# A change to a kernel

A Trainium2 kernel in raw Bass. Each change is traced through the code before it is run; then its result is given, and at the end why.

## The inputs

The reference program's inputs, by name, type and shape:

~~~text
L0_attn_x: float32 [8, 1024, 256]
L0_attn_W_attn: float32 [768, 256]
L0_attn_b_attn: float32 [768]
L0_attn_W_proj: float32 [256, 256]
L0_attn_b_proj: float32 [256]
L0_attn_rel_emb: float32 [32, 16]
L0_ffn_in_proj_w: float32 [768, 256]
L0_ffn_in_proj_b: float32 [768]
L0_ffn_out_proj_w: float32 [256, 256]
L0_ffn_out_proj_b: float32 [256]
L0_ffn_ln1_g: float32 [256]
L0_ffn_ln1_b: float32 [256]
L0_ffn_ln2_g: float32 [256]
L0_ffn_ln2_b: float32 [256]
L0_ffn_wg: float32 [256, 8]
L0_ffn_w1: float32 [8, 256, 1024]
L0_ffn_b1: float32 [8, 1024]
L0_ffn_w2: float32 [8, 1024, 256]
L0_ffn_b2: float32 [8, 256]
~~~

## The kernel

This version passes the check below. Parts that the changes do not touch are left out, as marked.

~~~python
from contextlib import ExitStack
import numpy as np
import concourse.bass as bass
from concourse import mybir
F32 = mybir.dt.float32
BF16 = mybir.dt.bfloat16
I32 = mybir.dt.int32
U32 = mybir.dt.uint32
ALU = mybir.AluOpType
ACT = mybir.ActivationFunctionType
AX = mybir.AxisListType
P = 128
B, T, C = 8, 1024, 256
S = B * T
KB = C // P
TILES = S // P
GT = 4
GW = GT * P
NG = TILES // GT
EPS = 1e-5
FH = 4
FD = C // FH
NE = 8
# ... lines 24 to 27 left out
HG = 4
# ... lines 29 to 39 left out
class Core:
    def __init__(self, nc, ctx):
        self.nc, self.ctx = nc, ctx
        self.ps = ctx.enter_context(nc.psum_tensor("banks", [P, 8, 512], F32))
        self.indirect = [ctx.enter_context(nc.semaphore(f"indirect{i}")) for i in range(16)]
    def keep(self, name, shape, dt=F32):
        return self.ctx.enter_context(self.nc.sbuf_tensor(name, shape, dt))
class Phase(ExitStack):
    def __init__(self, core, name):
        super().__init__()
        self.core, self.name, self.sems = core, name, []
    def sb(self, name, shape, dt=F32):
        return self.enter_context(self.core.nc.sbuf_tensor(f"{self.name}_{name}", shape, dt))
    def sem(self, name):
        sem = self.enter_context(self.core.nc.semaphore(f"{self.name}_{name}"))
        self.sems.append(sem)
        return sem
# ... lines 57 to 60 left out
        for sem in self.sems:
            self.core.nc.gpsimd.sem_clear(sem)
        self.core.nc.all_engine_barrier()
def wait_apart(eng, sem, value):
    eng.wait_ge(sem, value)
    if not isinstance(value, int):
        eng.nop(nofuse=True)
def row_bcast(ap_1d, n):
    return bass.AP(tensor=ap_1d.tensor, offset=ap_1d.offset, ap=[[0, P], [1, n]])
def groups(eng, count, lo, hi, body):
    for g in range(lo):
        body(g, g % 2)
    with eng.Fori(lo // 2, (count - hi) // 2) as it:
        for u in range(2):
            body(it * 2 + u, u)
    for g in range(count - hi, count):
        body(g, g % 2)
def under(g, k):
    return isinstance(g, int) and g < k
def over(ap, count, at):
    return ap.unsqueeze(at).to_broadcast(list(ap.shape[:at]) + [count] + list(ap.shape[at:]))
def prepare(core, d, relrow, neard, neardT, w12d, b12d):
    nc = core.nc
    FB = FF // P
    core.ident = core.keep("ident", [P, P])
    core.identb = core.keep("identb", [P, P], BF16)
    core.mask = core.keep("mask", [P, 4 * P], BF16)
    core.before = core.keep("before", [P, P])
    core.ones = core.keep("ones", [P, P])
    core.winT = core.keep("winT", [P, KB, 3 * C])
    core.woutT = core.keep("woutT", [P, KB, C])
    core.wattnT = core.keep("wattnT", [P, KB, 3 * C])
    core.wprojT = core.keep("wprojT", [P, KB, C])
    core.wg = core.keep("wg", [P, KB, NE])
    core.rows = {k: core.keep("row_" + k, [P, C]) for k in
                 ("ffn_v", "ffn_out", "ln1_g", "ln1_b", "ln2_g", "ln2_b", "attn_v", "proj")}
    core.ffn_qk_b = core.keep("ffn_qk_b", [P, 4])
    core.attn_qk_b = core.keep("attn_qk_b", [P, 4])
    core.mhalf = core.keep("mhalf", [P, GT])
    core.gatew = core.keep("gatew", [P, 2 * KB, 32])
    core.gate_in, core.gate_row = core.keep("gate_in", [P, 1]), core.keep("gate_row", [P, NE])
    core.fourth = core.keep("fourth", [P, 2 * NE])
    starts = bucket_starts()
    order = [(b, s) for b, s in enumerate(starts) if s is not None]
    with Phase(core, "const") as ph:
# ... lines 106 to 116 left out
        w12 = ph.sb("w12", [P, KB, NE * C])
        b12 = ph.sb("b12", [P, NE * C])
# ... lines 119 to 131 left out
        s_pool, s_dve, s_ident, s_tps, s_tsb, s_linesb = (
# ... lines 133 to 207 left out
        def _(dve):
# ... lines 209 to 220 left out
            for j, (b, lo) in enumerate(order):
                hi = order[j + 1][1] if j + 1 < len(order) else 2 * P
                w, at = hi - lo, 2 * P - hi
                while w:
                    step = min(w, P)
                    nc.vector.tensor_scalar(line[:, 0, at:at + step], zero[:, 0:step], rel[:, b:b + 1], None, ALU.add)
                    at, w = at + step, w - step
                w, at = hi - lo + (hi == 2 * P), P - 1 + lo
                while w:
                    step = min(w, P)
                    nc.vector.tensor_scalar(line[:, 1, at:at + step], zero[:, 0:step], rel[:, b:b + 1], None, ALU.add)
                    at, w = at + step, w - step
# ... lines 233 to 241 left out
            link(nc.vector.tensor_scalar(core.rows["ln2_g"][:, :], core.rows["ln2_g"][:, :], 0.5, None, ALU.mult))
# ... lines 243 to 287 left out
        def _(pe):
# ... lines 289 to 300 left out
            def turn(e):
                pe.wait_ge(s_ew[e % WB], e // WB * 32 + 32)
                for q in range(4):
                    if e:
                        pe.wait_ge(s_etsb, e * 4 - 3 + q)
                    for fb in range(2 * q, 2 * q + 2):
                        for k in range(KB):
                            at = (fb % 2 * KB + k) * P
# ... lines 309 to 342 left out
def ffn_attention(core, name, x, rows, logits, first):
# ... lines 344 to 346 left out
    with Phase(core, name) as ph:
# ... lines 348 to 350 left out
        xT = ph.sb("xT", [P, 2, KB, GW])
# ... lines 352 to 357 left out
        res = ph.sb("res", [P, GT, C])
# ... lines 359 to 380 left out
        bank = [core.ps[:, i, :] for i in range(8)]
# ... lines 382 to 394 left out
            def body(n, u):
                if not under(n, 2):
                    sp.wait_ge(s_xres, n - 1)
                    sp.wait_ge(s_xTps, 2 * n - 2)
                sp.dma_start(xin[:, u, :, :].rearrange("p t c -> p (t c)"),
                             xg[:, bass.ds(n * GT * C, GT * C)]).then_inc(s_load[u], 16)
                if not under(n, 1):
                    ahead(n - 1, 1 - u)
                if not under(n, 4):
                    store(n - 4, u)
# ... lines 405 to 613 left out
        def _(act):
            def exps(n, t):
# ... lines 616 to 618 left out
                for h in range(FH):
                    ins = nc.scalar.activation(prob[:, t % 2, h, :], bank[SC[t % 2]][:, h * P:(h + 1) * P], ACT.Exp,
                                               bias=negm[:, t % 2, h:h + 1], scale=1.0,
# ... lines 622 to 626 left out
            def xT_out(n, u, k):
                act.wait_ge(s_xTps, 2 * n + k + 1)
                if not under(n, 2):
                    act.wait_ge(s_gx, n - 1)
                    act.wait_ge(s_qkps, 4 * n - 4)
                    act.wait_ge(s_vps, 2 * n - 2)
                nc.scalar.copy(xT[:, u, k, :], bank[TR]).then_inc(s_xTsb, 1)
            def lgT_out(n):
# ... lines 635 to 637 left out
                nc.scalar.activation(lgT[:, :], bank[LG][:, 0:GW // 2], ACT.Identity, bias=core.gate_in[:, :], scale=1.0).then_inc(s_lgT, 1)
            def k_out(n, u, j):
                act.wait_ge(s_qkps, 4 * n + QK_ORDER.index(j) + 1)
                if not under(n, 2):
                    act.wait_ge(s_sps, 4 * n - 4)
                for a in range(2):
                    r = slice(a * FD, (a + 1) * FD)
                    ins = nc.scalar.activation(kT[r, u, 2 * (j - 2) + a, :], bank[QK][r, :], ACT.Identity,
                                               bias=core.ffn_qk_b[r, j:j + 1], scale=1.0)
# ... lines 647 to 654 left out
            if first:
                act.wait_ge(s_back, 1)
                nc.scalar.copy(wback[:, :, :].rearrange("p k c -> p (k c)"), bank[PT]).then_inc(s_wback, 1)
# ... lines 658 to 703 left out
        def _(dve):
            def x_stats(n, u):
# ... lines 706 to 714 left out
                nc.vector.tensor_scalar(xve[:, :], xmv[:, :, 1], EPS, None, ALU.add).then_inc(s_xve, 1)
# ... lines 716 to 722 left out
            def y_stats(n):
# ... lines 724 to 732 left out
                nc.vector.tensor_scalar(yve[:, :], ymv[:, :, 1], EPS, None, ALU.add).then_inc(s_yve, 1)
# ... lines 734 to 745 left out
            def normalise(n, t):
                dve.wait_ge(s_exp, 4 * n + t + 1)
                nc.vector.reciprocal(rinv[:, t % 2, :], rsum[:, t % 2, :]).then_inc(s_rinv, 1)
                dve.wait_ge(s_rinv, 4 * n + t + 1)
                for h in range(FH):
                    ins = nc.vector.tensor_scalar(prob[:, t % 2, h, :], prob[:, t % 2, h, :], rinv[:, t % 2, h:h + 1], None,
                                                  ALU.mult)
                ins.then_inc(s_pn, 1)
# ... lines 754 to 758 left out
            def q_out(n, u, j):
                dve.wait_ge(s_qkps, 4 * n + QK_ORDER.index(j) + 1)
                if not under(n, 2):
                    dve.wait_ge(s_sps, 4 * n - 4)
                nc.vector.tensor_scalar(qT[:, u, j, :], bank[QK], core.ffn_qk_b[:, j:j + 1], FD ** -0.5,
                                        ALU.add, ALU.mult).then_inc(s_qsb, 1)
            def v_out(n, u, h):
# ... lines 766 to 768 left out
                nc.vector.tensor_tensor(vv[:, u, 2 * h:2 * h + 2, :], bank[VY].rearrange("p (t c) -> p t c", t=2),
                                        over(core.rows["ffn_v"][:, :], 2, 1), ALU.add).then_inc(s_vsb, 1)
# ... lines 771 to 775 left out
            def logits_out(n):
                dve.wait_ge(s_lgtr, n + 1)
                dve.wait_ge(s_yrs, n + 1)
                for t in range(GT):
                    at = GW // 2 + (t % 2 * 2 + t // 2) * NE
# ... lines 781 to 785 left out
            def gate_weights():
# ... lines 787 to 795 left out
                for i in range(2):
                    for k in range(KB):
                        nc.vector.tensor_scalar(gh[:, k, i * NE:(i + 1) * NE], core.wg[:, k, :], cols[:, 2 * i + k:2 * i + k + 1],
                                                None, ALU.mult).then_inc(s_gh, 1)
# ... lines 800 to 861 left out
        def _(pool):
# ... lines 863 to 870 left out
            def y_scale(n, u):
                pool.wait_ge(s_yn, n + 1)
                nc.gpsimd.tensor_tensor(y1[:, u, :, :], y1[:, u, :, :], over(core.rows["ln1_g"][:, :], GT, 1),
                                        ALU.mult).then_inc(s_ymul, 1)
# ... lines 875 to 884 left out
            def x_ahead(n, u):
# ... lines 886 to 888 left out
                nc.gpsimd.tensor_tensor(xb[:, u, :, :], xin[:, u, :, :], over(core.rows["ln2_b"][:, :], GT, 1),
# ... lines 890 to 896 left out
            def body(n, u):
                prev, nxt, nxt2 = exist(n)
                if prev:
                    y_rstd(n - 1)
                if nxt2:
                    x_ahead(n + 2, u)
                    x_rstd(n + 2)
                if prev:
                    y_scale(n - 1, 1 - u)
                if nxt2:
                    x_bias(n + 2, u)
                if prev:
                    y_shift(n - 1, 1 - u)
            groups(pool, NG, 4, 2, body)
# ... lines 911 to 927 stand in the diff
        ei = tile("ei", NE, dt=I32)
        rowtot = tile("rowtot", NE + 1)
        base = tile("base", NE + 1)
        s_dve, s_iota, s_dif, s_ex, s_rt, s_base, s_drt, s_dbase = (ph.sem(x) for x in (
            "dve", "iota", "dif", "ex", "rt", "base", "drt", "dbase"))
        slot, bcol, acol = (tile(n, TILES, dt=I32) for n in ("slot", "bcol", "acol"))
        bf, af, number = (tile(n, TILES) for n in ("bf", "af", "number"))
# ... lines 935 to 942 stand in the diff
            "ib", "ni", "onb", "ona", "onm", "ong", "hot", "invps", "inv"))
# ... lines 944 to 962 stand in the diff
            sp.dma_start(w12[:, :, :].rearrange("p k c -> p (k c)"), w12d).then_inc(s_w, 16)
            sp.dma_start(b12[:, :], b12d).then_inc(s_w, 16)
        @block.gpsimd
        def _(pool):
            nc.gpsimd.iota(ei[:, :], pattern=[[1, NE]], base=0, channel_multiplier=0).then_inc(s_iota, 1)
            nc.gpsimd.iota(ib[:, :], pattern=[[1, P]], base=0, channel_multiplier=0).then_inc(s_ib, 1)
# ... lines 969 to 1041 stand in the diff
            nc.tensor.matmul(bank[0][:, 0:NE], core.before[:, :], rowtot[:, 0:NE], start=True, stop=True)
            nc.tensor.matmul(bank[1][:, 0:NE], core.ones[:, :], rowtot[:, 0:NE], start=True, stop=True).then_inc(s_base, 1)
            pe.wait_ge(s_drt, 1)
# ... lines 1045 to 1051 stand in the diff
                                          start=(i == 0), stop=(i == TILES - 1))
                mm.then_inc(s_hot if q < TILES // CT - 1 else s_invps, 1)
            pe.wait_ge(s_w, 32)
# ... lines 1055 to 1089 stand in the diff
            def link(ins):
                n[0] += 1
                ins.then_inc(s_dve, 1)
                dve.wait_ge(s_dve, n[0])
            V = nc.vector
            link(V.tensor_reduce(mx[:, :], logits[:, :, :], AX.X, ALU.max))
            V.tensor_tensor(dif[:, :, :], logits[:, :, :], over(mx[:, :], NE, 2), ALU.subtract).then_inc(s_dif, 1)
            dve.wait_ge(s_iota, 1)
            link(V.tensor_copy(eidx[:, :], ei[:, :]))
            link(V.tensor_scalar(ebase[:, :], eidx[:, :], float(CAP), None, ALU.mult))
            link(V.memset(onest[:, :], 1.0))
            dve.wait_ge(s_dif, 1)
            link(V.tensor_scalar(cand[:, :, :], dif[:, :, :], 0.0, -float(NE), ALU.is_ge, ALU.mult))
            link(V.tensor_tensor(cand[:, :, :], cand[:, :, :], over(eidx[:, :], TILES, 1), ALU.add))
            link(V.tensor_reduce(first[:, :], cand[:, :, :], AX.X, ALU.min))
            link(V.tensor_scalar(first[:, :], first[:, :], float(NE), None, ALU.add))
            link(V.tensor_tensor(hot[:, :, :], over(first[:, :], NE, 1), over(eidx[:, :], TILES, 2), ALU.is_equal))
            for e in range(NE):
                V.tensor_tensor_scan(scan[:, e, :], onest[:, :], hot[:, e, :], 0.0, ALU.mult, ALU.add)
            link(V.memset(t2[:, :], 0.0))
            V.tensor_copy(rowtot[:, 0:NE], scan[:, :, TILES - 1]).then_inc(s_rt, 1)
# ... lines 1111 to 1120 left out
            V.tensor_copy(rowtot[:, NE:NE + 1], dscan[:, TILES - 1:TILES]).then_inc(s_drt, 1)
# ... lines 1122 to 1138 left out
            link(V.tensor_reduce(t2[:, :], a3[:, :, :].rearrange("p e t -> p t e"), AX.X, ALU.add))
            link(V.tensor_tensor(t2[:, :], t2[:, :], rank[:, :], ALU.add))
            link(V.tensor_tensor(t2[:, :], t2[:, :], drop[:, :], ALU.mult))
            link(V.scalar_tensor_tensor(out=t3[:, :], in0=first[:, :], scalar=float(CAP), in1=loc[:, :],
                                        op0=ALU.mult, op1=ALU.add))
            link(V.tensor_tensor(t3[:, :], t3[:, :], keep[:, :], ALU.mult))
# ... lines 1145 to 1154 left out
            for q in range(TILES // CT):
                u, at = q % 2, slice(q * CT, (q + 1) * CT)
                if q >= 2:
                    dve.wait_ge(s_hot, q - 1)
                V.tensor_tensor(ona[:, u, :, TILES:2 * TILES], over(af[:, at], TILES, 2),
                                over(ib_f[:, 0:TILES], CT, 1), ALU.is_equal).then_inc(s_ona, 1)
                V.tensor_tensor(onb[:, u, :, :], over(bf[:, at], P, 2), over(ib_f[:, :], CT, 1),
                                ALU.is_equal).then_inc(s_onb, 1)
# ... lines 1163 to 1215 stand in the diff
    nc = core.nc
    rows = x.rearrange("(g t p) c -> g p t c", p=P, t=GT)
    with Phase(core, "qkv") as ph:
        xin = ph.sb("xin", [P, 2, GT, C])
        xT = ph.sb("xT", [P, 2, KB, GW])
        f = ph.sb("f", [P, 4, GW])
        part = ph.sb("part", [P, 4, 3, GW], BF16)
        xst, xmv, xve, xrs = ph.sb("xst", [P, GT, 6]), ph.sb("xmv", [P, GT, 2]), ph.sb("xve", [P, GT]), ph.sb("xrs", [P, GT])
        s_load = [ph.sem("load0"), ph.sem("load1")]
        s_store = [ph.sem(f"store{j}") for j in range(4)]
        (s_xst, s_xmv, s_xve, s_xrs, s_xn, s_tps, s_tsb0, s_tsb1, s_qkps, s_f, s_hi, s_r, s_mid, s_lo, s_vps, s_vsb) = (
            ph.sem(x) for x in ("xst", "xmv", "xve", "xrs", "xn", "tps", "tsb0", "tsb1", "qkps", "f", "hi", "r",
                                "mid", "lo", "vps", "vsb"))
        bank = [core.ps[:, i, :] for i in range(8)]
        QK, V = (2, 3, 6, 7), (4, 5)
        def exist(n):
            return not isinstance(n, int) or n < NG - 1, not isinstance(n, int) or n < NG - 2
        block = ph.block()
        @block.sync
        def _(sp):
# ... lines 1236 to 1242 left out
            def body(n, u):
                if exist(n)[1]:
                    load(n + 2, u)
                for j in range(4):
                    sp.wait_ge(s_lo, 4 * n + j + 1)
                    dst = (qd, kd)[j // 2][bass.ds((n - u) * P + (j % 2) * P, P), :, u * GW:(u + 1) * GW]
                    sp.dma_start(dst, part[:, j, :, :]).then_inc(s_store[j], 16)
# ... lines 1250 to 1254 left out
            def transposes(n, u):
                pe.wait_ge(s_xn, n + 1)
                if not under(n, 1):
                    pe.wait_ge(s_tsb0, n)
                    pe.wait_ge(s_tsb1, n)
                for k in range(KB):
                    for t in range(GT):
                        mm = nc.tensor.transpose(bank[k][:, t * P:(t + 1) * P], xin[:, u, t, k * P:(k + 1) * P],
                                                 core.ident[:, :])
                    mm.then_inc(s_tps, 1)
# ... lines 1265 to 1288 left out
        def _(act):
            def xT_out(n, u):
                act.wait_ge(s_tps, 2 * n + 1)
                nc.scalar.copy(xT[:, u, 0, :], bank[0]).then_inc(s_tsb0, 1)
            def high(n, j):
# ... lines 1294 to 1296 left out
                nc.scalar.copy(part[:, j, 0, :], f[:, j, :]).then_inc(s_hi, 1)
            def middle(n, j):
                act.wait_ge(s_r, 4 * n + j + 1)
                nc.scalar.copy(part[:, j, 1, :], f[:, j, :]).then_inc(s_mid, 1)
            xT_out(0, 0)
            def body(n, u):
                high(n, 0)
                high(n, 1)
                middle(n, 0)
                if exist(n)[0]:
                    xT_out(n + 1, 1 - u)
                high(n, 2)
                middle(n, 1)
                high(n, 3)
                middle(n, 2)
                middle(n, 3)
            groups(act, NG, 2, 2, body)
        @block.vector
        def _(dve):
            def x_stats(n, u):
# ... lines 1317 to 1325 left out
                nc.vector.tensor_scalar(xve[:, :], xmv[:, :, 1], EPS, None, ALU.add).then_inc(s_xve, 1)
# ... lines 1327 to 1332 left out
            def value(n, j):
# ... lines 1334 to 1336 left out
                nc.vector.tensor_scalar(f[:, j, :], bank[QK[j]], core.attn_qk_b[:, j:j + 1],
                                        -(AD ** -0.5) if j < 2 else 1.0, ALU.add, ALU.mult).then_inc(s_f, 1)
            def rest(n, j):
                dve.wait_ge(s_hi, 4 * n + j + 1)
                nc.vector.tensor_tensor(f[:, j, :], f[:, j, :], part[:, j, 0, :], ALU.subtract).then_inc(s_r, 1)
            def xT_out(n, u):
                dve.wait_ge(s_tps, 2 * n + 2)
                nc.vector.tensor_copy(xT[:, u, 1, :], bank[1]).then_inc(s_tsb1, 1)
# ... lines 1345 to 1376 left out
        def _(pool):
# ... lines 1378 to 1382 left out
            def body(n, u):
                for j in range(4):
                    pool.wait_ge(s_mid, 4 * n + j + 1)
                    nc.gpsimd.tensor_tensor(part[:, j, 2, :], f[:, j, :], part[:, j, 1, :], ALU.subtract).then_inc(s_lo, 1)
                if exist(n)[1]:
                    x_rstd(n + 2)
# ... lines 1389 to 1415 left out
def attention_core(core, qd, kd, neard, neardT, lowd, vall):
# ... lines 1417 to 1452 left out
    with Phase(core, "attn") as ph:
        qst = ph.sb("qst", [KROWS, 3, 2, HG, HW], BF16)
        kst = ph.sb("kst", [KROWS, 3, HG, T], BF16)
        bias = ph.sb("bias", [P, HG, T])
# ... lines 1457 to 1465 left out
        s_load = [ph.sem(f"load{i}") for i in range(3)]
        s_bT = [ph.sem(f"bT{i}") for i in range(3)]
        s_near = [ph.sem(f"near{hh}") for hh in range(HG)]
        s_part = [ph.sem("part0"), ph.sem("part1")]
        s_lowd = [ph.sem("lowd0"), ph.sem("lowd1")]
        s_row = [ph.sem("row0"), ph.sem("row1")]
        s_fin = [ph.sem("fin0"), ph.sem("fin1")]
        (s_vz, s_one, s_vb, s_bz, s_lz, s_S, s_low, s_lowT, s_chain, s_ST, s_exp, s_PV, s_Osb, s_Y, s_rinv,
         s_marked, s_seed) = (
            ph.sem(x) for x in ("vz", "one", "vb", "bz", "lz", "S", "low", "lowT", "chain", "ST", "exp", "PV", "Osb",
# ... lines 1476 to 1484 left out
        def last(n):
            return isinstance(n, int) and n == NU - 1
        block = ph.block()
        @block.sync
        def _(sp):
# ... lines 1490 to 1511 left out
            def rows(n, u, half):
# ... lines 1513 to 1527 left out
            def body(n, u):
                if not (isinstance(n, int) and n + 2 >= NU):
                    load(n + 2, (u + 2) % 3)
                if not last(n):
                    rows(*after(n, u), 0)
                if not (isinstance(n, int) and n + 2 >= NU):
                    near(n + 2)
                if not last(n):
                    rows(*after(n, u), 1)
            triples(sp, NU, 3, 2, body)
        @block.tensor
        def _(pe):
# ... lines 1540 to 1561 left out
            def tile(n, u, t):
# ... lines 1563 to 1571 left out
                at = 0
# ... lines 1573 to 1579 left out
            def weigh_v(n, u, g):
# ... lines 1581 to 1587 left out
                for i in range(TILES_OF[g]):
                    at = 0
# ... lines 1590 to 1613 left out
            def body(n, u):
                for t in range(NT):
                    tile(n, u, t)
                    for k, (kind, x, at) in enumerate(SEQ):
                        if at == t and kind == "step" and not last(n):
                            free(n, k)
                            scores(*after(n, u), x, k)
                    if t in PV_AT:
                        weigh_v(n, u, PV_AT[t])
                    if t == 1 and not under(n, 1):
                        weigh_v(*before(n, u), NGR - 1)
                    for k, (kind, x, at) in enumerate(SEQ):
                        if at == t and kind == "turn" and not (x == 1 and under(n, 1)):
                            free(n, k)
                            turn_back(n - x, x, k)
            triples(pe, NU, 3, 2, body)
            weigh_v(NU - 1, (NU - 1) % 3, NGR - 1)
            pe.wait_ge(s_fin[0], NU)
            pe.wait_ge(s_fin[1], NU - 1)
            turn_back(NU - 1, 1, 0)
        @block.scalar
        def _(act):
            def seed(n, u, t):
                pieces = TILE[t][4]
                if t == 0:
                    act.wait_ge(s_bT[u], (n - u) * 64 // 3 + 64 if isinstance(n, int) else (n - u) // 3 * 64 + 64)
# ... lines 1640 to 1642 left out
                if all(near_block(*p[1:3]) for p in pieces):
                    nc.scalar.copy(tbank[t % 3].rearrange("p (a c) -> p a c", a=2), over(near[:, 0:2 * P], 2, 1)
                                   ).then_inc(s_seed, 1)
                else:
                    nc.scalar.copy(tbank[t % 3][:, 3 * P:4 * P], bias[:, 0, 0:P])
                    nc.scalar.copy(tbank[t % 3][:, 0:3 * P], near).then_inc(s_seed, 1)
# ... lines 1649 to 1661 left out
            def copy_o(n, half):
# ... lines 1663 to 1665 left out
                nc.scalar.copy(oT[:, :], obank).then_inc(s_Osb, 1)
            def body(n, u):
                for t in range(NT):
                    exps(n, u, t)
                    if t == COPY_AT[0]:
                        copy_o(n, 0)
                    if t == COPY_AT[1] and not under(n, 1):
                        copy_o(n - 1, 1)
# ... lines 1674 to 1680 left out
        def _(dve):
            def minimum(n, s, k):
# ... lines 1683 to 1688 left out
                part = score[k % 2][:, 0:w]
# ... lines 1690 to 1698 left out
            def finish(n, half, k):
                dve.wait_ge(s_Y, 2 * n + half + 1)
                turned = score[k % 2][:, 0:HW].rearrange("p (i h d) -> p i h d", i=HALF, h=HG)
                nc.vector.reciprocal(rinv[:, half, :, :], turned[:, :, :, AD]).then_inc(s_rinv, 1)
                dve.wait_ge(s_rinv, 2 * n + half + 1)
                nc.vector.tensor_tensor(
# ... lines 1705 to 1707 left out
                    over(rinv[:, half, :, :].rearrange("p i h -> p (i h)"), AD, 2), ALU.mult).then_inc(s_fin[half], 1)
            nc.vector.memset(bias[:, :, 0:T - 2 * P], 0.0).then_inc(s_bz, 1)
# ... lines 1710 to 1717 left out
            def body(n, u):
                for k, (kind, x, t) in enumerate(SEQ):
                    if kind == "step" and not last(n):
                        minimum(n + 1, x, k)
                        if x == STEPS // 2 - 1:
                            turn_low(n + 1, 0)
                        if x == STEPS - 1:
                            turn_low(n + 1, 1)
                    if kind == "turn" and not (x == 1 and under(n, 1)):
                        finish(n - x, x, k)
# ... lines 1728 to 1730 left out
        def _(pool):
# ... lines 1732 to 1736 left out
            def parts(n, half):
                count = 6 * n + 3 * half
# ... lines 1739 to 1742 left out
                wait_apart(pool, s_chain, count + 1)
                nc.gpsimd.tensor_tensor(lowr[:, half, :], lowT[:, half, :], lowp[:, half, 0, :],
                                        ALU.subtract).then_inc(s_chain, 1)
                wait_apart(pool, s_chain, count + 2)
                nc.gpsimd.tensor_copy(lowp[:, half, 1, :], lowr[:, half, :]).then_inc(s_chain, 1)
                wait_apart(pool, s_chain, count + 3)
# ... lines 1749 to 1759 left out
            def body(n, u):
                if not last(n):
                    values(*after(n, u))
                    parts(n + 1, 0)
                    parts(n + 1, 1)
            triples(pool, NU, 3, 2, body)
def attention_out(core, x, vall, out):
    nc = core.nc
    rows, outs = (a.rearrange("(g t p) c -> g p t c", p=P, t=GT) for a in (x, out))
    with Phase(core, "proj") as ph:
# ... lines 1770 to 1772 left out
        s_load = [ph.sem("load0"), ph.sem("load1")]
        s_store = [ph.sem("store0"), ph.sem("store1")]
        s_y, s_xb, s_tps, s_tsb0, s_tsb1, s_ops, s_osb = (ph.sem(x) for x in (
            "y", "xb", "tps", "tsb0", "tsb1", "ops", "osb"))
        bank = [core.ps[:, i, :] for i in range(8)]
# ... lines 1778 to 1780 left out
            def body(n, u):
                if not under(n, 2):
                    sp.wait_ge(s_store[u], (n - u) * 8)
                sp.dma_start(xr[:, u, :, :], rows[bass.ds(n, 1), :, :, :].rearrange(
                    "o p t c -> p (o t) c")).then_inc(s_load[u], 16)
# ... lines 1786 to 1788 left out
            def body(n, u):
                if not under(n, 2):
                    pool.wait_ge(s_tps, 2 * (n - 1))
                nc.gpsimd.tensor_copy(y[:, u, :, :].rearrange("p t (g d) -> p t g d", g=NHG),
                                      vall[:, bass.ds((n - u) * 2, NHG), u * GT:(u + 1) * GT, :].rearrange(
                                          "p g t d -> p t g d")).then_inc(s_y, 1)
# ... lines 1795 to 1797 left out
            def transposes(n, u):
                pe.wait_ge(s_y, n + 1)
                if not under(n, 2):
                    pe.wait_ge(s_tsb0, n - 1)
                    pe.wait_ge(s_tsb1, n - 1)
                for k in range(KB):
                    for t in range(GT):
                        mm = nc.tensor.transpose(bank[2 * u + k][:, t * P:(t + 1) * P], y[:, u, t, k * P:(k + 1) * P],
                                                 core.ident[:, :])
                    mm.then_inc(s_tps, 1)
            transposes(0, 0)
            def body(n, u):
                if not (isinstance(n, int) and n == NG - 1):
                    transposes(n + 1, 1 - u)
                pe.wait_ge(s_tsb0, n + 1)
                pe.wait_ge(s_tsb1, n + 1)
                for h in range(2):
                    if not under(n, 1):
                        pe.wait_ge(s_osb, 2 * n - 1 + h)
                    for t in (2 * h, 2 * h + 1):
                        for k in range(KB):
                            mm = nc.tensor.matmul(bank[4 + h][:, (t % 2) * C:(t % 2 + 1) * C],
                                                  yT[:, u, k, t * P:(t + 1) * P], core.wprojT[:, k, :],
                                                  start=(k == 0), stop=(k == KB - 1))
                    mm.then_inc(s_ops, 1)
            groups(pe, NG, 2, 2, body)
        @block.scalar
        def _(act):
            def yT_out(n, u):
                act.wait_ge(s_tps, 2 * n + 1)
                nc.scalar.copy(yT[:, u, 0, :], bank[2 * u]).then_inc(s_tsb0, 1)
            yT_out(0, 0)
            def body(n, u):
                if not (isinstance(n, int) and n == NG - 1):
                    yT_out(n + 1, 1 - u)
                act.wait_ge(s_osb, 2 * n + 2)
                act.dma_start(outs[bass.ds(n, 1), :, :, :].rearrange("o p t c -> p (o t) c"),
                              xr[:, u, :, :]).then_inc(s_store[u], 16)
            groups(act, NG, 2, 2, body)
# ... lines 1837 to 1839 left out
        def _(dve):
# ... lines 1841 to 1844 left out
            def body(n, u):
                if not (isinstance(n, int) and n == NG - 1):
                    yT_out(n + 1, 1 - u)
                dve.wait_ge(s_load[u], (n - u) * 8 + 16)
                nc.vector.tensor_tensor(xr[:, u, :, :], xr[:, u, :, :], over(core.rows["proj"][:, :], GT, 1),
                                        ALU.add).then_inc(s_xb, 1)
                dve.wait_ge(s_xb, n + 1)
                for h in range(2):
                    dve.wait_ge(s_ops, 2 * n + h + 1)
                    nc.vector.tensor_tensor(xr[:, u, 2 * h:2 * h + 2, :],
                                            bank[4 + h].rearrange("p (t c) -> p t c", t=2),
                                            xr[:, u, 2 * h:2 * h + 2, :], ALU.add).then_inc(s_osb, 1)
            groups(dve, NG, 2, 2, body)
def ffn(core, name, x, rows, w12d, b12d, out, turn):
# ... lines 1859 to 1865 stand in the diff
    x = d["L0_attn_x"].rearrange("b t c -> (b t) c")
    y = out.rearrange("b t c -> (b t) c")
    x1, x2 = (scratch(n, (S, C)) for n in ("x1", "x2"))
    rows = scratch("rows", (S, 2 * C))
    w12d, b12d = scratch("w12d", (P, KB * NE * C)), scratch("b12d", (P, NE * C))
    qd, kd = (scratch(n, (B * C, 3, T), BF16) for n in ("qparts", "kparts"))
# ... lines 1872 to 1875 left out
    with ExitStack() as ctx:
        core = Core(nc, ctx)
        prepare(core, d, relrow, neard, neardT, w12d, b12d)
        ffn(core, "ffn1", x, rows, w12d, b12d, x1, 0)
# ... lines 1880 to 1884 left out
        ffn(core, "ffn2", x2, rows, w12d, b12d, y, 1)
# ... lines 1886 to 1901 left out
    (shape, dtype), = _OUTS
# ... lines 1903 to 1906 left out
~~~

## The check

Each version is built for the chip and then run in the instruction-level simulator with its race detector on. The run must end, and the outputs must be finite and agree with the reference within bounds. A version can fail by a data race, a semaphore race, a deadlock, NaN or inf, wrong values, a read of memory that it has not written, or a refusal by the build. The simulator fills memory that was never written with NaN and refuses most reads of bytes that still belong to an earlier tile.

## Change 1, to the kernel above

~~~diff
--- before.py
+++ after.py
@@ -911,17 +911,24 @@
             y_rstd(NG - 1)
             y_scale(NG - 1, (NG - 1) % 2)
             y_shift(NG - 1, (NG - 1) % 2)
-def tail(core, name, logits, rows, w12d, b12d, out, base0):
+def tail(core, name, logits, rows, w12d, b12d, out, turn):
     nc = core.nc
-    RING = 8
+    AHEAD = 6
     CT = TILES // NG * 2
+    MINE = (2, 5)
     with Phase(core, name) as ph:
         def tile(n, *shape, dt=F32):
             return ph.sb(n, [P, *shape], dt)
         mx, se, first, keep, loc, rank, drop, dscan, t2, t3 = (tile(n, TILES) for n in (
             "mx", "se", "first", "keep", "loc", "rank", "drop", "dscan", "t2", "t3"))
-        dif, ex, cand = (tile(n, TILES, NE) for n in ("dif", "ex", "cand"))
-        hot, scan, a3, b3 = (tile(n, NE, TILES) for n in ("hot", "scan", "a3", "b3"))
+        xs = ph.sb("xs", [P, NG, GT, 2 * C])
+        late = xs[:, NG - 4:NG, :, :].rearrange("p g t c -> p (g t c)")
+        def shared(k, n, count, *shape):
+            names = " ".join("abcd"[:len(shape)])
+            return [late[:, k + i * n:k + (i + 1) * n].rearrange(f"p ({names}) -> p {names}", **dict(zip(names.split(), shape)))
+                    for i in range(count)]
+        dif, ex, cand = shared(0, TILES * NE, 3, TILES, NE)
+        hot, scan, a3, b3 = shared(3 * TILES * NE, TILES * NE, 4, NE, TILES)
         onest = tile("onest", TILES)
         eidx, ebase, tot, cnt, free, fend, fbeg, off = (tile(n, NE) for n in (
             "eidx", "ebase", "tot", "cnt", "free", "fend", "fbeg", "off"))
@@ -935,8 +942,7 @@
         gate, zero = tile("gate", TILES), tile("zero", 1)
         s_zero = ph.sem("zero")
         ib, ib_f = tile("ib", P, dt=I32), tile("ibf", P)
-        onb = tile("onb", 2, CT, P)
-        ona = tile("ona", 2, CT, 2 * TILES)
+        onb, ona = shared(7 * TILES * NE, 2 * CT * P, 2, 2, CT, P)
         ni = tile("ni", TILES, dt=I32)
         inv, gates = tile("inv", TILES, dt=U32), tile("gates", TILES)
         s_ib, s_ni, s_onb, s_ona, s_onm, s_ong, s_hot, s_invps, s_inv = (ph.sem(x) for x in (
@@ -944,19 +950,28 @@
         w12 = ph.sb("w12", [P, KB, NE * C])
         b12 = ph.sb("b12", [P, NE * C])
         s_w = ph.sem("w")
-        xs = ph.sb("xs", [P, RING, GT, 2 * C])
         xT = ph.sb("xT", [P, 2, KB, GW])
-        res = ph.sb("res", [P, RING, GT, C])
         st = ph.sb("st", [P, GT, 6])
         mv, ve, rs, nb = (ph.sb(n, s) for n, s in (("mv", [P, 2, GT, 2]), ("ve", [P, 2, GT]),
                                                    ("rs", [P, 2, GT]), ("nb", [P, 2, GT])))
-        s_got, s_sent = core.indirect[0:RING], core.indirect[8:8 + RING]
+        s_got, s_sent = core.indirect[0:2], core.indirect[2]
+        got0, sent0 = turn * 16 * TILES // 2, turn * 16 * TILES
         s_tps, s_tsb, s_zps, s_sum, s_st, s_mv, s_ve, s_sd, s_inv2, s_rs, s_norm, s_scaled, s_fin, s_marked, s_seed = (
             ph.sem(x) for x in ("tps", "tsb", "zps", "sum", "st", "mv", "ve", "sd", "inv2", "rs", "norm", "scaled", "fin",
                                 "marked", "seed"))
+        gnow = ph.sb("gnow", [P, 2, GT])
+        s_gnow, s_mine = ph.sem("gnow"), ph.sem("mine")
         bank = [core.ps[:, i, :] for i in range(8)]
-        def got(eng, n):
-            eng.wait_ge(s_got[n % RING], base0 + 16 * GT * (n // RING + 1))
+        def last(n):
+            return isinstance(n, int) and n == NG - 1
+        def got(eng, n, u):
+            eng.wait_ge(s_got[u], (n - u) * (8 * GT) + got0 + 16 * GT)
+        def row(n, t, lo, hi):
+            return xs[:, bass.ds(n, 1), t, lo:hi].rearrange("p o c -> p (o c)")
+        def all_rows(n, lo, hi):
+            return xs[:, bass.ds(n, 1), :, lo:hi].rearrange("p o t c -> p (o t) c")
+        def expert(n, u):
+            return bass.ds((n - u) * (C // 2), C)
         block = ph.block()
         @block.sync
         def _(sp):
@@ -969,73 +984,75 @@
             nc.gpsimd.iota(ni[:, :], pattern=[[1, TILES]], base=0, channel_multiplier=TILES).then_inc(s_ni, 1)
             nc.gpsimd.memset(zero[:, :], 0.0).then_inc(s_zero, 1)
             def gather(n):
+                if n >= 2:
+                    got(pool, n - 2, n % 2)
                 for t in range(GT):
                     i = n * GT + t
-                    pool.indirect_dma_start(xs[:, n % RING, t, :], None, rows,
+                    pool.indirect_dma_start(xs[:, n, t, :], None, rows,
                                             bass.IndirectOffsetOnAxis(ap=inv[:, i:i + 1], axis=0)
-                                            ).then_inc(s_got[n % RING], 16)
+                                            ).then_inc(s_got[n % 2], 16)
             pool.wait_ge(s_inv, 1)
-            for n in range(RING):
+            for n in range(AHEAD):
                 gather(n)
             for n in range(NG):
                 pool.wait_ge(s_fin, n + 1)
                 for t in range(GT):
                     i = n * GT + t
                     pool.indirect_dma_start(out, bass.IndirectOffsetOnAxis(ap=inv[:, i:i + 1], axis=0),
-                                            res[:, n % RING, t, :], None).then_inc(s_sent[n % RING], 16)
-                if n + RING < NG:
-                    gather(n + RING)
-            for q in range(RING):
-                pool.wait_ge(s_sent[q], base0 + 16 * TILES // RING)
+                                            xs[:, n, t, 0:C], None).then_inc(s_sent, 16)
+                if n + AHEAD < NG:
+                    gather(n + AHEAD)
+            pool.wait_ge(s_sent, sent0 + 16 * TILES)
         @block.scalar
         def _(act):
             act.wait_ge(s_dif, 1)
             nc.scalar.activation(ex[:, :, :], dif[:, :, :], ACT.Exp).then_inc(s_ex, 1)
             act.wait_ge(s_zero, 1)
             for q in range(TILES // CT):
-                act.wait_ge(s_onm, q + 1)
+                if q in MINE:
+                    continue
+                act.wait_ge(s_ona, q + 1)
                 for k in range(CT):
                     i = q * CT + k
                     ins = nc.scalar.activation(ona[:, q % 2, k, TILES:2 * TILES], ona[:, q % 2, k, TILES:2 * TILES],
                                                ACT.Identity, bias=zero[:, :], scale=gate[:, i:i + 1])
                 ins.then_inc(s_ong, 1)
-            def xT_out(n):
+            def xT_out(n, u):
                 for k in range(KB):
                     act.wait_ge(s_tps, 2 * n + k + 1)
-                    if n >= 2:
-                        act.wait_ge(s_zps, 2 * (n - 1))
-                    nc.scalar.copy(xT[:, n % 2, k, :], bank[2 * (n % 2) + k]).then_inc(s_tsb, 1)
-            def seeds(n):
-                at = n * NE // NG * C
+                    if not under(n, 2):
+                        act.wait_ge(s_zps, 2 * n - 2)
+                    nc.scalar.copy(xT[:, u, k, :], bank[2 * u + k]).then_inc(s_tsb, 1)
+            def seeds(n, u):
                 for h in range(2):
-                    if n >= 2:
+                    if not under(n, 2):
                         act.wait_ge(s_sum, 2 * n - 3 + h)
-                    nc.scalar.copy(bank[4 + 2 * (n % 2) + h].rearrange("p (t c) -> p t c", t=2),
-                                   over(b12[:, at:at + C], 2, 1)).then_inc(s_seed, 1)
-            def root(n):
+                    nc.scalar.copy(bank[4 + 2 * u + h].rearrange("p (t c) -> p t c", t=2),
+                                   over(b12[:, expert(n, u)], 2, 1)).then_inc(s_seed, 1)
+            def root(n, u):
                 act.wait_ge(s_ve, n + 1)
-                nc.scalar.activation(ve[:, n % 2, :], ve[:, n % 2, :], ACT.Sqrt).then_inc(s_sd, 1)
-            def normalise(n):
-                r = n % RING
+                nc.scalar.activation(ve[:, u, :], ve[:, u, :], ACT.Sqrt).then_inc(s_sd, 1)
+            def normalise(n, u):
                 act.wait_ge(s_rs, n + 1)
                 for t in range(GT):
-                    ins = nc.scalar.activation(res[:, r, t, :], res[:, r, t, :], ACT.Identity,
-                                               bias=nb[:, n % 2, t:t + 1], scale=rs[:, n % 2, t:t + 1])
+                    ins = nc.scalar.activation(row(n, t, 0, C), row(n, t, 0, C), ACT.Identity,
+                                               bias=nb[:, u, t:t + 1], scale=rs[:, u, t:t + 1])
                 ins.then_inc(s_norm, 1)
             act.wait_ge(s_w, 32)
             act.wait_ge(s_marked, 4)
-            seeds(0)
-            seeds(1)
-            xT_out(0)
-            for n in range(NG):
-                if n + 1 < NG:
-                    xT_out(n + 1)
-                if n + 1 < NG and n:
-                    seeds(n + 1)
-                root(n)
-                if n:
-                    normalise(n - 1)
-            normalise(NG - 1)
+            seeds(0, 0)
+            seeds(1, 1)
+            xT_out(0, 0)
+            def body(n, u):
+                if not last(n):
+                    xT_out(n + 1, 1 - u)
+                if not last(n) and not under(n, 1):
+                    seeds(n + 1, 1 - u)
+                root(n, u)
+                if not under(n, 1):
+                    normalise(n - 1, 1 - u)
+            groups(act, NG, 2, 2, body)
+            normalise(NG - 1, (NG - 1) % 2)
         @block.tensor
         def _(pe):
             pe.wait_ge(s_rt, 1)
@@ -1045,7 +1062,10 @@
             nc.tensor.matmul(bank[2][:, 0:1], core.before[:, :], rowtot[:, NE:NE + 1], start=True, stop=True).then_inc(s_dbase, 1)
             for q in range(TILES // CT):
                 pe.wait_ge(s_onm, q + 1)
-                pe.wait_ge(s_ong, q + 1)
+                if q in MINE:
+                    pe.wait_ge(s_mine, MINE.index(q) + 1)
+                else:
+                    pe.wait_ge(s_ong, q + 1 - sum(m < q for m in MINE))
                 for k in range(CT):
                     i = q * CT + k
                     mm = nc.tensor.matmul(bank[3][:, 0:2 * TILES], onb[:, q % 2, k, :], ona[:, q % 2, k, :],
@@ -1055,35 +1075,35 @@
             for i in range(4):
                 mm = nc.tensor.matmul(bank[4 + i], core.ones[:, :], w12[:, 0, 0:2 * C], start=True, stop=True)
                 mm.then_inc(s_marked, 1)
-            def transposes(n):
-                r = n % RING
-                got(pe, n)
+            def transposes(n, u):
+                got(pe, n, u)
                 if n >= 2:
-                    pe.wait_ge(s_tsb, 2 * (n - 1))
+                    pe.wait_ge(s_tsb, 2 * n - 2)
                 elif n == 1:
                     pe.wait_ge(s_inv, 1)
                 for k in range(KB):
                     for t in range(GT):
-                        mm = nc.tensor.transpose(bank[2 * (n % 2) + k][:, t * P:(t + 1) * P],
-                                                 xs[:, r, t, k * P:(k + 1) * P], core.ident[:, :])
+                        mm = nc.tensor.transpose(bank[2 * u + k][:, t * P:(t + 1) * P],
+                                                 xs[:, n, t, k * P:(k + 1) * P], core.ident[:, :])
                     mm.then_inc(s_tps, 1)
-            def products(n):
+            def products(n, u):
                 pe.wait_ge(s_tsb, 2 * n + 2)
-                at = n * NE // NG * C
                 for h in range(2):
                     pe.wait_ge(s_seed, 2 * n + h + 1)
-                    to = bank[4 + 2 * (n % 2) + h]
+                    to = bank[4 + 2 * u + h]
                     for t in (2 * h, 2 * h + 1):
                         part = to[:, (t % 2) * C:(t % 2 + 1) * C]
                         for k in range(KB):
-                            mm = nc.tensor.matmul(part, xT[:, n % 2, k, t * P:(t + 1) * P], w12[:, k, at:at + C],
+                            mm = nc.tensor.matmul(part, xT[:, u, k, t * P:(t + 1) * P], w12[:, k, expert(n, u)],
                                                   start=False, stop=(k == KB - 1), skip_group_check=True)
                     mm.then_inc(s_zps, 1)
-            transposes(0)
+            transposes(0, 0)
+            def body(n, u):
+                if not last(n):
+                    transposes(n + 1, 1 - u)
+                products(n, u)
             for n in range(NG):
-                if n + 1 < NG:
-                    transposes(n + 1)
-                products(n)
+                body(n, n % 2)
         @block.vector
         def _(dve):
             n = [0]
@@ -1163,53 +1183,58 @@
                 dve.wait_ge(s_ona, q + 1)
                 V.tensor_tensor(ona[:, u, :, 0:TILES], ona[:, u, :, TILES:2 * TILES], over(number[:, at], TILES, 2),
                                 ALU.mult).then_inc(s_onm, 1)
+                if q in MINE:
+                    dve.wait_ge(s_onm, q + 1)
+                    V.tensor_tensor(ona[:, u, :, TILES:2 * TILES], ona[:, u, :, TILES:2 * TILES], over(gate[:, at], TILES, 2),
+                                    ALU.mult).then_inc(s_mine, 1)
             dve.wait_ge(s_invps, 1)
             V.tensor_copy(gates[:, :], bank[3][:, TILES:2 * TILES])
             V.tensor_copy(inv[:, :], bank[3][:, 0:TILES]).then_inc(s_inv, 1)
-            def sums(n):
-                r = n % RING
-                got(dve, n)
-                if n >= RING:
-                    dve.wait_ge(s_sent[r], base0 + 16 * GT * (n // RING))
+            def sums(n, u):
+                got(dve, n, u)
+                wait_apart(dve, s_zps, 2 * n + 1)
+                nc.vector.tensor_copy(gnow[:, u, :], gates[:, bass.ds(n * GT, GT)]).then_inc(s_gnow, 1)
+                dve.wait_ge(s_gnow, n + 1)
                 for h in range(2):
-                    dve.wait_ge(s_zps, 2 * n + h + 1)
+                    if h:
+                        dve.wait_ge(s_zps, 2 * n + 2)
                     for t in (2 * h, 2 * h + 1):
                         ins = nc.vector.scalar_tensor_tensor(
-                            out=res[:, r, t, :], in0=bank[4 + 2 * (n % 2) + h][:, (t % 2) * C:(t % 2 + 1) * C],
-                            scalar=gates[:, n * GT + t:n * GT + t + 1], in1=xs[:, r, t, 0:C], op0=ALU.mult, op1=ALU.add)
+                            out=row(n, t, 0, C), in0=bank[4 + 2 * u + h][:, (t % 2) * C:(t % 2 + 1) * C],
+                            scalar=gnow[:, u, t:t + 1], in1=row(n, t, 0, C), op0=ALU.mult, op1=ALU.add)
                     ins.then_inc(s_sum, 1)
-                dve.wait_ge(s_sum, 2 * n + 2)
+                wait_apart(dve, s_sum, 2 * n + 2)
                 for t in range(GT):
-                    ins = nc.vector.bn_stats(st[:, t, :], res[:, r, t, :])
+                    ins = nc.vector.bn_stats(st[:, t, :], row(n, t, 0, C))
                 ins.then_inc(s_st, 1)
-                dve.wait_ge(s_st, n + 1)
+                wait_apart(dve, s_st, n + 1)
                 for t in range(GT):
-                    ins = nc.vector.bn_aggr(mv[:, n % 2, t, :], st[:, t, :])
+                    ins = nc.vector.bn_aggr(mv[:, u, t, :], st[:, t, :])
                 ins.then_inc(s_mv, 1)
                 dve.wait_ge(s_mv, n + 1)
-                nc.vector.tensor_scalar(ve[:, n % 2, :], mv[:, n % 2, :, 1], EPS, None, ALU.add).then_inc(s_ve, 1)
-            def factors(n):
+                nc.vector.tensor_scalar(ve[:, u, :], mv[:, u, :, 1], EPS, None, ALU.add).then_inc(s_ve, 1)
+            def factors(n, u):
                 dve.wait_ge(s_sd, n + 1)
-                if n >= 2:
+                if not under(n, 2):
                     dve.wait_ge(s_norm, n - 1)
-                nc.vector.reciprocal(rs[:, n % 2, :], ve[:, n % 2, :]).then_inc(s_inv2, 1)
+                nc.vector.reciprocal(rs[:, u, :], ve[:, u, :]).then_inc(s_inv2, 1)
                 dve.wait_ge(s_inv2, n + 1)
-                nc.vector.scalar_tensor_tensor(out=nb[:, n % 2, :], in0=mv[:, n % 2, :, 0], scalar=-1.0,
-                                               in1=rs[:, n % 2, :], op0=ALU.mult, op1=ALU.mult).then_inc(s_rs, 1)
+                nc.vector.scalar_tensor_tensor(out=nb[:, u, :], in0=mv[:, u, :, 0], scalar=-1.0,
+                                               in1=rs[:, u, :], op0=ALU.mult, op1=ALU.mult).then_inc(s_rs, 1)
             def scale(n):
-                r = n % RING
                 dve.wait_ge(s_norm, n + 1)
-                nc.vector.tensor_tensor(res[:, r, :, :], res[:, r, :, :], over(core.rows["ln2_g"][:, :], GT, 1),
+                nc.vector.tensor_tensor(all_rows(n, 0, C), all_rows(n, 0, C), over(core.rows["ln2_g"][:, :], GT, 1),
                                         ALU.mult).then_inc(s_scaled, 1)
                 dve.wait_ge(s_scaled, n + 1)
-                nc.vector.tensor_tensor(res[:, r, :, :], res[:, r, :, :], xs[:, r, :, C:2 * C], ALU.add).then_inc(s_fin, 1)
-            for n in range(NG):
-                sums(n)
-                if n:
-                    factors(n - 1)
-                if n >= 2:
+                nc.vector.tensor_tensor(all_rows(n, 0, C), all_rows(n, 0, C), all_rows(n, C, 2 * C), ALU.add).then_inc(s_fin, 1)
+            def body(n, u):
+                sums(n, u)
+                if not under(n, 1):
+                    factors(n - 1, 1 - u)
+                if not under(n, 2):
                     scale(n - 2)
-            factors(NG - 1)
+            groups(dve, NG, 2, 2, body)
+            factors(NG - 1, (NG - 1) % 2)
             scale(NG - 2)
             scale(NG - 1)
 def attention_qkv(core, x, qd, kd, vall):
@@ -1859,7 +1884,7 @@
     with Phase(core, name) as ph:
         logits = ph.sb("logits", [P, TILES, NE])
         ffn_attention(core, name + "_a", x, rows, logits, turn == 0)
-        tail(core, name + "_t", logits, rows, w12d, b12d, out, turn * 16 * TILES // 8)
+        tail(core, name + "_t", logits, rows, w12d, b12d, out, turn)
 def macaron(nc, d, out):
     def scratch(name, shape, dt=F32):
         return nc.dram_tensor(name, shape, dt, kind="Internal").ap()
~~~

### Trace

1. Inventory, in diff order.
   - `tail` header: `base0` becomes `turn`; `RING` goes, `AHEAD = 6` and `MINE = (2, 5)` come. `xs` becomes [P, 16, 4, 512]. `dif, ex, cand, hot, scan, a3, b3` become views of groups 12 to 15 of `xs`.
   - `onb, ona` become views of the same area.
   - `res` goes; `s_got` is two semaphores, `s_sent` one; `gnow`, `s_gnow`, `s_mine` are new; helpers `last`, `got`, `row`, `all_rows`, `expert`.
   - Pool: gathers by absolute group, scatters from `xs[:, n, t, 0:C]`.
   - ACT: gate scaling skips MINE and waits `s_ona`; the main loop goes through `groups`.
   - PE: waits on `s_mine` or a reduced `s_ong`; banks by `u`.
   - DVE: MINE scaling, `gnow`, in-place sums in `xs`, `groups`.
   - `ffn`: passes `turn`.

2. Do the shared views fit? `late` has 4*4*512 = 8192 elements per partition. The three [64, 8] views take 0 to 1536, the four [8, 64] views 1536 to 3584, `onb` 3584 to 5632 and `ona` 5632 to 7680. `ona`'s last dimension is P = 128 = 2*TILES. They are disjoint and inside. In space, the old buffers were 64 + 32 + 14 + 16 = 126 KiB and `xs` is now 128 KiB, so growth is about 2 KiB. With constants near 28 KiB, w12 and b12 24, xT 8, logits 2 and small tiles, the total stays near 200 KiB or below, against about 208 usable by the Trainium skill's SBUF page.

3. Does a gather land on a live view? The first gathers are groups 0 to 5. Group 12 is gathered after `pool.wait_ge(s_fin, 7)`. `s_fin` comes from DVE after `dve.wait_ge(s_invps, 1)`, which follows the last one-hot matmul, which followed ACT's last `s_ong`. The views are dead by then.

4. Can different increments meet a wait on `s_got`? Each group gives 4*16 = 64 to `s_got[n % 2]`. `got` for n = 0 waits 64, n = 1 waits 0*32 + 64 = 64, n = 8 waits 8*32 + 64 = 320 = 5*64, n = 15 waits 14*32 + 64 = 512. Gather n first waits for group n-2 in full, so one group is in flight per semaphore and the sum cannot be filled by a later one. Second turn: got0 = 512 matches the 512 already there. `s_sent` collects 64*16 = 1024 per turn and is awaited only at the total, with sent0 = 1024. Closed by the counts.

5. The one-hot loop, where two engines touch the upper half of `ona`. DVE for q, u = q % 2, writes `ona[:, u, :, TILES:2 * TILES]` with `.then_inc(s_ona, 1)`, writes `onb`, then does `dve.wait_ge(s_ona, q + 1)` and
   `V.tensor_tensor(ona[:, u, :, 0:TILES], ona[:, u, :, TILES:2 * TILES], over(number[:, at], ...)).then_inc(s_onm, 1)`.
   That last instruction reads the upper half. ACT writes the same upper half in place, scaled by `gate[:, i:i + 1]`. The old ACT wait was `act.wait_ge(s_onm, q + 1)`, met only after DVE's read. The new one is `act.wait_ge(s_ona, q + 1)`.

6. By hand at q = 0. `s_ona` reaches 1 when the one-hot is written. From there ACT may start scaling `ona[:, 0, 0, 64:128]`. DVE still has the `onb` compare over 8*128 elements ahead, and only then reads `ona[:, 0, :, 64:128]` for the number product. Is there any other wait between them? ACT has earlier waits on `s_dif` and `s_zero` only; on the DVE side `s_ona` is its own increment and nothing waits on `s_ong`. Neither order is imposed. A middle trip, q = 3: ACT waits `s_ona >= 4`, DVE reads slot 1 after the same 4; again free. The last, q = 7, `s_ona >= 8`, is the same. For q = 2 and 5 ACT skips, and DVE reads first, raises `s_onm`, waits for it, then scales: ordered. So six of eight trips have an unordered ACT write against a DVE read. If ACT gets there first, the row number is multiplied by the gate too and `inv` becomes a wrong row index.

7. PE's side of that loop. `pe.wait_ge(s_onm, q + 1)` and `s_ong` with q + 1 less the MINE entries below q: q = 0 waits 1, q = 3 waits 3, q = 7 waits 6; ACT raises six in all. `s_mine` waits 1 at q = 2 and 2 at q = 5. These guard the matmul reads, but both engines' accesses lie before them, so they do not separate the pair of step 6.

8. Slot reuse: DVE waits `s_hot >= q - 1` before overwriting slot u, which follows the matmul of q-2 and therefore ACT's writes. This closes only the cross-trip reuse.

9. The main loop. `expert(n, u)` gives (n-u)*128: n = 0 and 1 give 0, n = 2 gives 256, n = 15 gives 1792, equal to the old n//2*256. `gnow[:, u]` is written for n after the sums of n-2, which DVE waited for through `s_sum`. `rs` is rewritten after `s_norm >= n - 1`, the normalise of n-2. `row(n, t, 0, C)` is overwritten in place by `scalar_tensor_tensor`; the PE transposes that read it finished before `s_zps >= 2n+1`, because products need `s_tsb`. Both of its inputs suit VectorE: one from PSUM, one from SBUF.

10. Deadlock: DVE body n needs PE's products n and ACT's seeds n, which need sums of n-2. `factors(n-1)` needs root(n-1). `scale(n-2)` needs normalise(n-2), issued in ACT's body n-1. Pool releases group n+6 after `s_fin` n+1, raised in DVE's body n+2, before group n+6 is wanted. No cycle is seen.

11. Weighing. The counts, space and slots hold; the fault is the ACT wait on `s_ona`, which leaves its in-place write of `ona`'s upper half unordered with DVE's read for the number product. The missing order exists on every schedule, and the first trip of the first `tail` already has it. Wrong indices would be a consequence met later. The forecast is a data race.

Verdict before the run: it fails with a data race (chance of passing: 3 in 100).

### Result

The version failed with a data race.

~~~text
RaceCondition: Single-core race (core 0)
WRITE(ffn1_t_xs) without proper synchronization with prior op READ(ffn1_t_xs) which is DVE instruction #1267, but this WRITE is only synchronized with DVE instructions through #1265.
Prior Instruction I-5424 : DVE TensorTensor wait:S[ffn1_t_ona]>=1 out=[dt.float32@ffn1_t_xs_set+30208:[[32768, 128], [128, 8], [1, 64]]] in=[dt.float32@ffn1_t_xs_set+30272:[[32768, 128], [128, 8], [1, 64]], dt.float32@ffn1_t_number_set:[[64, 128], [1, 8], [0, 64]]] op=AluOpType.mult  update:S[ffn1_t_onm]++1
Current Instruction I-4636 : ACT Activation wait:S[ffn1_t_ona]>=1 out=[dt.float32@ffn1_t_xs_set+30272:[[32768, 128], [1, 64]]] in=[dt.float32@ffn1_t_xs_set+30272:[[32768, 128], [1, 64]], dt.float32@ffn1_t_zero_set:[[1, 128], [1, 1]], dt.float32@ffn1_t_gate_set:[[64, 128], [1, 1]], 0] func=ActivationFunctionType.Identity 
~~~

## Trying a fix

Steps 5 and 6 found this fault. The WRITE, I-4636, is ACT's gate scaling at offset 30272 behind `S[ffn1_t_ona]>=1`; the READ, I-5424, is DVE #1267, the number product, while ACT is ordered only through #1265. ACT has to wait for that product's own increment, `s_onm`.

~~~diff
--- before.py
+++ after.py
@@ -1012,5 +1012,5 @@
                 if q in MINE:
                     continue
-                act.wait_ge(s_ona, q + 1)
+                act.wait_ge(s_onm, q + 1)
                 for k in range(CT):
                     i = q * CT + k
~~~

`s_onm` rises once per trip, at the number product, in MINE trips too, so `q + 1` counts exactly that read, and the wait also covers the one-hot write before it. DVE raises it without needing ACT's scaling of the same trip, so no cycle arises and no space changes. The risk is a second fault in the reworked main loop, where sums, scatters and register-held waits have not yet run. Chance of passing: 77 in 100.

The patched version passed the check.

The pass confirms that the moved wait was the fault the check met, and that the reworked main loop runs in the simulator; the patched version was not run on a chip. The patch cures the race with no more order than needed. On six trips it gives up the overlap of ACT's gate scaling with DVE's `onb` compare, which DVE issues before the `number` product; the overlap with that product was the race itself. Adding those trips to `MINE`, whose scaling DVE does itself, would be another place to mend.

## Why change 1 failed

The deciding rule, which the message and the code give, is that an in-place write must be ordered after the other engine's last read of the values it replaces, not merely after the write that filled them. Before change 1, `act.wait_ge(s_onm, q + 1)` gave that order.

A chip would be exposed too. The Trainium skill's architecture overview says that engines run in parallel and meet only through semaphores. If ACT wrote first, the row numbers would be multiplied by the gate and `inv` would hold wrong indices; this was not run.

The trace in hindsight. Steps 5 and 6 decided it. Step 7 rightly showed that PE's waits come after both accesses, and step 8 that `s_hot` closes only slot reuse.

Recounted and holding: the view offsets (`onb` 3584 to 5632, `ona` to 7680), 126 KiB of old buffers against 128 KiB, `s_got` values 64, 320 and 512, six `s_ong` increments, and `expert` offsets 256 and 1792.

The patched version keeps the shared views, the two `s_got` semaphores and the in-place sums. Its pass settles those doubts for the simulator only, and no second fault showed.

To carry over. When a change moves the wait ahead of a write to an earlier semaphore, list every instruction on any engine that uses those bytes and that the old wait put before the write, and check that the new wait, or another one, still does so for each.
